# A change to a kernel

A Trainium2 kernel in raw Bass. Each change is traced through the code before it is run; then its result is given, and at the end why.

## The inputs

From the reference program:

~~~python
kernel_name = 'mk_conv_preact_d2_conv_nhwc384_r2_5b3025'
~~~

The reference program's inputs, by name, type and shape:

~~~text
x: float32 [16, 56, 56, 192]
L0_conv_A: float32 [192, 192]
L0_conv_Bm: float32 [192, 192]
L0_conv_Cm: float32 [192, 192]
L0_conv_ln1_w: float32 [192]
L0_conv_ln1_b: float32 [192]
L0_conv_ln2_w: float32 [192]
L0_conv_ln2_b: float32 [192]
L0_conv_W1: float32 [192, 768]
L0_conv_b1: float32 [768]
L0_conv_W2: float32 [768, 192]
L0_conv_b2: float32 [192]
L1_conv_qkv_w: float32 [576, 192]
L1_conv_qkv_b: float32 [576]
L1_conv_proj_w: float32 [192, 192]
L1_conv_proj_b: float32 [192]
L1_conv_rpb_table: float32 [169, 12]
~~~

## The kernel

This version passes the check below. Parts that the changes do not touch are left out, as marked.

~~~python
from contextlib import ExitStack
import numpy as np
import concourse.bass as bass
from concourse import mybir
fp32 = mybir.dt.float32
f32r = mybir.dt.float32r
ALU = mybir.AluOpType
ACT = mybir.ActivationFunctionType
AX = mybir.AxisListType
IMGS, SIDE, C = 16, 56, 192
WS = 7
CELLS = SIDE // WS
WINS = CELLS * CELLS
T = WS * WS
SHIFT = 3
GROUPS, CG = 32, C // 32
HID = 4 * C
HEADS, HD = 12, 16
P = 128
CB = C - P
JP = HEADS // 2
NT = IMGS // 2
TPC = 4
CHUNKS = NT // TPC
NTOK = TPC * P
FT = HID // P
STEPS = T * CHUNKS
GN_EPS = LN_EPS = 1e-5
UNITS = CELLS * IMGS
SLOT = 64
UP = CELLS // 2
CROW = CELLS + 2
def cell_tokens():
    return [(int(i < SHIFT), int(j < SHIFT), i, j) for i in range(WS) for j in range(WS)]
def upto(engine, semaphore, count):
    if isinstance(count, int) and count <= 0:
        return
    engine.wait_ge(semaphore, count)
def build(nc, x, A, Bm, Cm, ln1, ln2, W1, b1, W2, b2,
          qkvT, qkv_b, projT, proj_b, rpb, image_mean, identity, onehot, shift_mask, group_of, out):
    top = ExitStack()
    def sem(name):
        return top.enter_context(nc.semaphore(name))
    with top:
        x1_cells = nc.dram_tensor("x1_cells", [CROW, IMGS, CROW, T, C], fp32).ap()
        TH = P // GROUPS
        def keep(name, shape):
            return top.enter_context(nc.sbuf_tensor(name, shape, fp32))
        ident = keep("ident", [P, P])
        img_mean = keep("img_mean", [P, 2])
        neg_half = keep("neg_half", [P, TPC])
        acc_x = keep("acc_x", [P, NT, C])
        acc_x2 = keep("acc_x2", [P, NT, C])
        class Split:
            def __init__(self, ctx, name, cols):
                self.parts = [ctx.enter_context(nc.sbuf_tensor(f"{name}_{k}", [P, cols], f32r))
# ... lines 57 to 61 left out
        with ExitStack() as ctx:
            def sb(name, shape, dt=fp32, where=ctx):
                return where.enter_context(nc.sbuf_tensor(name, shape, dt))
            def ps(name, shape, where=ctx):
                return where.enter_context(nc.psum_tensor(name, shape, fp32))
            R1 = sb("R1", [P, NT, C])
            M1 = sb("M1", [P, NT, C])
            W_B, W_A, W_C = (Split(ctx, name, C) for name in ("wB", "wA", "wC"))
# ... lines 70 to 75 left out
            WEIGHT_LOADS = 11
            with ExitStack() as pre:
                XS = 3
# ... lines 79 to 102 left out
                def _(sp):
                    for k in range(NT):
                        if k >= XS:
                            sp.wait_ge(s_bn, k - XS + 1)
                        sp.dma_start(xs[k % XS][:, :, :], x[k]).then_inc(s_xs[k % XS], 16)
                @block.scalar
                def _(act):
                    for dst, src in ((ident[:, :], identity), (img_mean[:, :], image_mean),
                                     (raw_2[:, :, :], W2.rearrange("(f p) n -> p f n", p=P)),
                                     (b2b[:, :], b2.partition_broadcast(P)),
                                     (l1[:, :, :], ln1), (l2[:, :, :], ln2), (b1c[:, :], b1)):
                        act.dma_start(dst, src).then_inc(s_w, 16)
                    for raw, src in ((raw_B, Bm), (raw_A, A), (raw_C, Cm), (raw_1, W1)):
                        act.dma_start(raw[:, :, :], src.rearrange("(k p) n -> p k n", p=P)).then_inc(s_w, 16)
                    act.wait_ge(s_fold, 1)
                    for full, parts in ((fold_B, W_B), (raw_A, W_A), (raw_C, W_C), (fold_1, W_1)):
                        for t in range(2):
                            act.activation(parts.parts[2 * t][:, :], full[:, t, :], ACT.Copy)
                    act.activation(w2[:, :, 0, :], raw_2[:, :, :], ACT.Copy).then_inc(s_wh, 1)
                @block.gpsimd
                def _(pool):
                    pool.memset(acc_x[:, :, :], 0.0)
                    pool.memset(acc_x2[:, :, :], 0.0)
                    pool.memset(neg_half[:, :], -0.5).then_inc(s_i0, 1)
                    pool.wait_ge(s_i0, 1)
                    pool.wait_ge(s_wh, 1)
                    for full, parts in ((fold_B, W_B), (raw_A, W_A), (raw_C, W_C), (fold_1, W_1)):
                        for t in range(2):
                            pool.tensor_tensor(parts.parts[2 * t + 1][:, :], full[:, t, :],
                                               parts.parts[2 * t][:, :], ALU.subtract)
                    pool.tensor_tensor(w2[:, :, 1, :], raw_2[:, :, :], w2[:, :, 0, :], ALU.subtract)
                    pool.wait_ge(s_fold, 11)
                    pool.tensor_tensor(gtab[:, 0, :, :], gvar[:, :, :],
                                       neg_half[:, :].rearrange("p (a b) -> p a b", a=2), ALU.pow).then_inc(s_pow, 1)
# ... lines 137 to 187 left out
                def _(pe):
                    pe.wait_ge(s_w, 16 * WEIGHT_LOADS)
                    rows = (P, CB)
                    for m in range(2):
                        for t in range(2):
                            pe.matmul(ps_g[0:rows[m], m:m + 1], raw_B[0:rows[t], t, P * m:P * m + rows[m]],
                                      l1[0:rows[t], t, 1:2], start=(t == 0), stop=(t == 1))
                    for f in range(FT):
                        for t in range(2):
                            last = pe.matmul(ps_g[:, 8 + f:9 + f], raw_1[0:rows[t], t, P * f:P * (f + 1)],
                                             l2[0:rows[t], t, 1:2], start=(t == 0), stop=(t == 1))
                    last.then_inc(s_sum, 1)
                    pe.wait_ge(s_fold, 7)
                    for a in range(2):
                        for h in range(2):
                            last = pe.matmul(ps_h[:, 4 * a + 2 * h:4 * a + 2 * h + 2],
                                             pm[:, a, P * h:P * (h + 1)], img_mean[:, :], start=True, stop=True)
                    last.then_inc(s_sum, 1)
                    pe.wait_ge(s_fold, 13)
                    for a in range(2):
                        for h in range(2):
                            last = pe.matmul(ps_g[:, 256 * a + P * h:256 * a + P * (h + 1)],
                                             gwide[:, 4 * a + 2 * h:4 * a + 2 * h + 2, :].rearrange("p q w -> p (q w)"),
                                             ident[:, :], start=True, stop=True)
                    last.then_inc(s_sum, 1)
# ... lines 213 to 224 left out
            LO_DVE, LO_POOL = (0, 1, 4, 5), (2, 3)
# ... lines 226 to 258 left out
            STORES = 16 * 2 * (TPC + 3)
# ... lines 260 to 271 left out
            def _(sp):
                def slot(t, c):
                    n = CHUNKS * t + c
                    if there(n + 2):
                        upto(sp, s_res, n + 1)
                        sp.dma_start(xt[c][:, :, :],
                                     x[TPC * c:TPC * (c + 1), :, bass.ds(t + 1, 1), :]
                                     .rearrange("k p t c -> p k (t c)")).then_inc(s_x[c], 16)
                    if there(n - 1):
                        d, u = (1 - c), (t if c else t - 1)
                        i = u // WS
                        a, b = (WS + SHIFT - 1 - i) // WS, (WS + SHIFT - 1 - u % WS) // WS
                        sp.wait_ge(s_init, 1)
                        sp.wait_ge(s_x1, n)
                        for q in range(2):
                            imgs = slice(2 * TPC * d + q, 2 * TPC * (d + 1), 2)
                            base = q * WINS
                            rows, cols = bass.ds(1 - a, CELLS), bass.ds(1 - b, CELLS)
                            row, col = bass.ds(CELLS + 1 - a, 1), bass.ds(CELLS + 1 - b, 1)
                            parts = [(x1[d][base:base + WINS, k, :],
                                      x1_cells[rows, imgs.start + 2 * k, cols, bass.ds(u, 1), :]
                                      .rearrange("r w t c -> r w (t c)")) for k in range(TPC)]
                            parts += [(x1[d][base:base + CELLS, :, :],
                                       x1_cells[row, imgs, cols, bass.ds(u, 1), :]
                                       .rearrange("r k w t c -> (r w) k (t c)")),
                                      (x1[d][base:base + WINS:CELLS, :, :],
                                       x1_cells[rows, imgs, col, bass.ds(u, 1), :]
                                       .rearrange("r k w t c -> (r w) k (t c)")),
                                      (x1[d][base:base + 1, :, :],
                                       x1_cells[row, imgs, col, bass.ds(u, 1), :]
                                       .rearrange("r k w t c -> (r w) k (t c)"))]
                            for src, dst in parts:
                                sp.dma_start(dst, src).then_inc(s_st[d], 16)
                slots(sp, slot)
                for d in range(2):
                    sp.wait_ge(s_st[d], STORES * T)
            @block.scalar
            def _(act):
                act.wait_ge(s_init, 1)
                def upper_parts(hi, full):
                    act.activation(hi[:, 0, :], full[:, 0, :], ACT.Copy)
                    return act.activation(hi[0:CB, 1, :], full[0:CB, 1, :], ACT.Copy)
                def slot(t, c):
                    n = CHUNKS * t + c
                    if there(n + 1):
                        d = 1 - c
                        act.wait_ge(s_scan, n + 2)
                        upto(act, s_cm, n)
                        for k, rows in enumerate((P, CB)):
                            last = act.activation(h_hi[d][0:rows, k, :], ps_h[0:rows, k, :], ACT.Identity,
                                                  bias=hbias[0:rows, k:k + 1])
                        last.then_inc(s_hh, 1)
                    if there(n):
                        act.wait_ge(s_t2, n + 1)
                        upper_parts(y_hi, ps_g).then_inc(s_yh, 1)
                    if there(n):
                        for f in range(FT):
                            act.wait_ge(s_w1, FT * n + f + 1)
                            if f == 0:
                                upto(act, s_w2, n)
                            elif f >= 4:
                                act.wait_ge(s_gld, len(LO_DVE) * n + LO_DVE.index(f - 4) + 1)
                            act.activation(gF[f % 4][:, :], ps_g[:, f % 2, :], ACT.Gelu,
                                           bias=b1f[:, f:f + 1]).then_inc(s_gelu, 1)
                            for g in range(max(f - 1, 0), f + (f == FT - 1)):
                                act.wait_ge(s_gelu, FT * n + g + 1)
                                act.activation(g_hi[:, g, :], gF[g % 4][:, :], ACT.Copy).then_inc(s_gh, 1)
                    if there(n + 2):
                        act.wait_ge(s_t1, n + 3)
                        upto(act, s_scan, n + 1)
                        upper_parts(xn_hi[c], ps_h).then_inc(s_xh, 1)
                slots(act, slot)
# ... lines 344 to 545 left out
        bias_tab = [[top.enter_context(nc.sbuf_tensor(f"bias_{r}{k}", [P, HEADS, T], fp32)) for k in range(2)]
                    for r in range(2)]
        with ExitStack() as ctx:
            def sb(name, shape, dt=fp32):
                return ctx.enter_context(nc.sbuf_tensor(name, shape, dt))
            def ps(name, shape):
                return ctx.enter_context(nc.psum_tensor(name, shape, fp32))
            NG = NT * GROUPS
            RPB = (2 * WS - 1) ** 2
            hot0, hot1 = sb("hot0", [P, T, T]), sb("hot1", [RPB - P, T, T])
            tab0, tab1 = sb("tab0", [P, HEADS]), sb("tab1", [RPB - P, HEADS])
            mask = sb("mask", [P, 4, T])
            pm2 = sb("pm2", [P, 2, NG])
# ... lines 559 to 562 left out
            PARAMS = 7
            params = sb("params", [P, IMGS, PARAMS])
            base = sb("base", [P, HEADS, T])
            MB = 512 // HEADS
            s_l = sem("tables_loaded")
            s_v2, s_p2, s_m2 = sem("gn2_steps"), sem("gn2_rstd"), sem("gn2_sums")
            s_e2, s_sh2, s_q2 = sem("gn2_by_channel"), sem("gn2_shifts"), sem("gn2_shifts_projected")
            s_par = sem("unit_parameters_ready")
            s_b2 = sem("bias_gathered")
            NW = 2 * UP
            T2 = 2 * T
            UW = UP * T2
            PA = P // (2 * HD)
            JB = JP // 2
            HB = HEADS // 3
            QB = 256
            W_QKV = Split(ctx, "wqkv", 3 * C)
            raw = sb("raw_qkv", [P, 2, 3 * C])
            wp = sb("wp", [P, 2, C])
            bqkv = sb("bqkv", [P, 5])
            pbb = sb("pbb", [P, C])
            xb = [sb(f"xb{b}", [P, UP, C]) for b in range(2)]
            par = [sb(f"par{b}", [P, PARAMS]) for b in range(2)]
            vb = [sb(f"vb{b}", [P, 2]) for b in range(2)]
            rs = [sb(f"rs{b}", [P, UP, C]) for b in range(2)]
            yo = [sb(f"yo{b}", [P, UP, C]) for b in range(2)]
            x_hi, x_lo = sb("x_hi", [P, 2, UW], f32r), sb("x_lo", [P, UW], f32r)
            Q = [sb(f"Q{b}", [P, 2, NW, SLOT]) for b in range(2)]
            K = sb("K", [P, 2, NW, T])
            Kp = [sb(f"Kp{b}", [P, 2, HB, NW, T]) for b in range(2)]
            V = sb("V", [P, UP, C])
            Vx = [sb(f"Vx{b}", [P, NW, 2 * HD * JP]) for b in range(2)]
            L = [sb(f"L{b}", [P, HEADS, T]) for b in range(UP)]
            E = [sb(f"E{b}", [P, HEADS, T]) for b in range(UP)]
            mx = [sb(f"mx{b}", [P, HEADS]) for b in range(UP)]
            sm = [sb(f"sm{b}", [P, HEADS]) for b in range(UP)]
            ri = [sb(f"ri{b}", [P, HEADS]) for b in range(UP)]
            PT = [sb(f"PT{b}", [P, JP, T2]) for b in range(2)]
            oT = [[sb(f"oT{b}{p}", [P, 2, T2]) for p in range(UP)] for b in range(2)]
            ps_s = ps("ps_s", [P, 2, 512])
            ps_t = ps("ps_t", [P, 2, 512])
            ps_v = ps("ps_v", [P, 512])
            OUT0, TURN, QK, VAL, OUT1 = 0, 1, 3, 6, 8
            banks = [ps(f"ps_w{b}", [P, 512]) for b in range(3)]
            def ps_w(task):
                return banks[task % 3]
            ps_m, ps_b, ps_e, ps_q = banks[0], ps_s, banks[1], banks[2]
            def s_block(b):
                return ps_s[:, :, :].rearrange("p a (b n) -> p (a b) n", n=QB)[:, b, 0:HB * T]
            def v_sum(half):
                return ps_w(VAL + half)[0:T2, 0:2 * C].rearrange("p (a c) -> p a c", a=2)
            def copied(engine, i, c):
                v = 2 * i + c + 1
                if not isinstance(v, int) or v >= 1:
                    engine.wait_ge(s_vx[c], 16 * V_SPREADS * (i + 1))
            s_w3, s_i3 = sem("attention_weights_loaded"), sem("attention_init")
            s_pad, s_tabs = sem("attention_pads_set"), sem("tables_done")
            s_xb = [sem(f"unit_loaded{b}") for b in range(2)]
            s_vb = sem("value_bias_kept")
            s_tx, s_xh, s_xl = sem("unit_transposed"), sem("unit_upper_parts"), sem("unit_lower_parts")
            s_ws3 = sem("attention_weights_upper_parts")
            s_qk, s_qkm, s_qb = sem("queries_keys_summed"), sem("queries_keys_masked"), sem("queries_b_masked")
            s_kp = [sem(f"keys_spread{b}") for b in range(2)]
            s_v, s_vc = sem("v_summed"), [sem(f"v_copied{half}") for half in range(2)]
            s_vx = [sem(f"v_spread{b}") for b in range(2)]
            s_sc, s_lg, s_mx = sem("scores_summed"), sem("logits"), sem("row_maxima")
            s_sub, s_sbp = sem("maxima_off_first_heads"), sem("maxima_off_last_heads")
            HS = HEADS // 2
            s_ex, s_sm, s_ri, s_nm = sem("exponentials"), sem("row_sums"), sem("row_reciprocals"), sem("probabilities")
            s_pt, s_ptc = sem("probs_transposed"), sem("probs_copied")
            s_pv, s_o = sem("values_summed"), sem("heads_ready")
            s_pj, s_yo = sem("projected"), sem("unit_out_ready")
            s_rs = sem("unit_residual")
            s_so = [sem(f"unit_stored{b}") for b in range(2)]
            LOADS = 1 + 1
            WEIGHT_LOADS3 = 5
            K_SPREADS = 2 * HB
            CHUNK_OF = (1, 2, 0)
            V_SPREADS = 2 * 2
            block = ctx.enter_context(nc.Block())
            def units(engine, slot):
                last_row = IMGS * (CELLS - 1)
# ... lines 645 to 649 left out
                with engine.Fori(last_row // 2, UNITS // 2 - 1) as i:
                    slot(i, 0, 1)
                    slot(i, 1, 1)
                for u in (UNITS - 2, UNITS - 1, UNITS):
                    slot(u // 2, u % 2, 1)
            def is_unit(u):
                return not isinstance(u, int) or 0 <= u < UNITS
            def lagged(u, c, p):
                return (u, c, p - 2) if p >= 2 else (u - 1, 1 - c, p + 2)
            def key_block(b):
                return (64 * (b // 2), b % 2)
            @block.sync
            def _(sp):
                for dst, src in ((hot0[:, :, :], onehot[0:P]), (hot1[:, :, :], onehot[P:RPB]),
                                 (groups[:, :], group_of), (tab0[:, :], rpb[0:P]), (tab1[:, :], rpb[P:RPB]), (mask[:, :, :], shift_mask)):
                    sp.dma_start(dst, src).then_inc(s_l, 16)
                for dst, src in ((raw[:, :, :], qkvT.rearrange("(k p) n -> p k n", p=P)),
                                 (wp[:, 0, :], projT[0:P]), (wp[0:CB, 1, :], projT[P:C]),
                                 (bqkv[:, :], qkv_b),
                                 (pbb[:, :], proj_b.partition_broadcast(P))):
                    sp.dma_start(dst, src).then_inc(s_w3, 16)
                sp.wait_ge(s_par, 1)
                x1_rows = x1_cells.rearrange("r k w t c -> (r k) w t c")
                def load(i, c):
                    u = 2 * i + c
                    src = x1_rows[bass.ds(u + IMGS, 1), 1:1 + NW, :, :].rearrange("u (p w) t c -> (u w t) p c", w=2)
                    sp.dma_start(xb[c][0:T2, :, :], src).then_inc(s_xb[c], 16)
                    sp.dma_start(par[c][:, :], params[:, bass.ds(u % IMGS, 1), :].rearrange("p u s -> p (u s)"))\
                      .then_inc(s_xb[c], 16)
                def slot(i, c, r):
                    u = 2 * i + c
                    if is_unit(u + 2):
                        upto(sp, s_rs, u + 1)
                        upto(sp, s_vb, u + 1)
                        load(i + 1, c)
                    if is_unit(u + 1):
                        d = 1 - c
                        sp.wait_ge(s_qkm, 3 * (u + 1) + 1)
                        for k, count in ((1, CB), (0, P)):
                            if k == 0:
                                sp.wait_ge(s_qkm, 3 * (u + 1) + 2)
                            for e in range(HB):
                                rows = slice(e, count, HB)
                                sp.dma_start(Kp[d][rows, k, e, :, :], K[rows, k, :, :]).then_inc(s_kp[d], 16)
                        for half in range(2):
                            sp.wait_ge(s_vc[half], u + 2)
                        for w in range(2):
                            for e in range(2):
                                sp.dma_start(Vx[d][T * e:T * (e + 1), w:NW:2, JP * HD * e:JP * HD * (e + 1)],
                                             V[T * w:T * (w + 1), :, JP * HD * e:JP * HD * (e + 1)])\
                                  .then_inc(s_vx[d], 16)
                    if is_unit(u - 1):
                        d = 1 - c
                        sp.wait_ge(s_yo, 2 * u)
                        sp.dma_start(out[bass.ds(u - 1, 1), :, :, :, :].rearrange("u p w t c -> (u w t) p c"),
                                     yo[d][0:T2, :, :]).then_inc(s_so[d], 16)
                units(sp, slot)
                for d in range(2):
                    sp.wait_ge(s_so[d], 16 * UNITS // 2)
            @block.gpsimd
            def _(pool):
# ... lines 711 to 725 left out
                def norm(u, p):
# ... lines 727 to 729 left out
                    pool.tensor_tensor(e, e, ri[p][:, :].unsqueeze(2).to_broadcast([P, HEADS, T]), ALU.mult)\
                        .then_inc(s_nm, 1)
                def less_max(u, p):
                    pool.wait_ge(s_mx, UP * u + p + 1)
                    l = L[p][:, HS:HEADS, :]
                    pool.tensor_tensor(l, l, mx[p][:, HS:HEADS].unsqueeze(2).to_broadcast([P, HEADS - HS, T]),
                                       ALU.subtract).then_inc(s_sbp, 1)
                def slot(i, c, r):
                    u = 2 * i + c
                    for p in range(UP):
# ... lines 740 to 750 left out
                        if is_unit(u + 1) and p == 3:
                            v, d = u + 1, 1 - c
                            pool.wait_ge(s_qkm, 3 * v + 3)
                            pool.wait_ge(s_qb, v + 1)
                            upto(pool, s_o, UP * (v - 1))
                            pool.tensor_tensor(vb[d][:, :], par[d][:, 5:7], bqkv[:, 3:5], ALU.add).then_inc(s_vb, 1)
                units(pool, slot)
            @block.scalar
            def _(act):
# ... lines 760 to 772 left out
                def evacuated(i, c, step):
                    v, d, m = 2 * i + c + 1, 1 - c, CHUNK_OF[step]
                    full = ps_w(QK + step)[:, 0:UW].rearrange("p (w t) -> p w t", t=T)
                    act.wait_ge(s_qk, 3 * v + step + 1)
                    if m == 0:
                        upto(act, s_sc, UP * (v - 1))
                        last = act.activation(Q[d][:, 0, :, 0:T], full, ACT.Identity, bias=par[d][:, 2:3])
                    else:
                        rows, k = (CB, 1) if m == 1 else (P, 0)
                        if m == 1 and (not isinstance(v, int) or v >= 1):
                            act.wait_ge(s_kp[1 - d], 16 * K_SPREADS * (i + 1))
                        last = act.activation(K[0:rows, k, :, :], full[0:rows], ACT.Identity,
                                              bias=par[d][0:rows, 2 + m:3 + m])
                    last.then_inc(s_qkm, 1)
                def slot(i, c, r):
                    u = 2 * i + c
                    nxt = is_unit(u + 1)
                    for p in range(UP):
                        pu, pp = (u, p - 1) if p else (u - 1, UP - 1)
                        if is_unit(pu):
                            k = UP * u + p - 1
                            act.wait_ge(s_sub, k + 1)
                            act.wait_ge(s_sbp, k + 1)
                            upto(act, s_pt, k - 3)
                            act.activation(E[pp][:, :, :], L[pp][:, :, :], ACT.Exp).then_inc(s_ex, 1)
                        if nxt and p == 2:
                            evacuated(i, c, 1)
                        lu, lc, lp = lagged(u, c, p)
                        k = UP * u + p - 2
                        if is_unit(lu):
                            act.wait_ge(s_pt, k + 1)
                            upto(act, s_pv, k - 1)
                            act.activation(PT[lp % 2][0:T2, :, :].rearrange("p (a b) (w t) -> p a (b w) t", a=2, w=2),
                                           ps_t[0:T2, :, 0:JB * P].rearrange("p a (n t) -> p a n t", t=SLOT)[:, :, :, 0:T],
                                           ACT.Copy).then_inc(s_ptc, 1)
                        if nxt and p == 1:
                            evacuated(i, c, 0)
                        if nxt and p == 2:
                            evacuated(i, c, 2)
                        if nxt and p == 3:
                            act.wait_ge(s_v, 2 * (u + 1) + 2)
                            copied(act, i, c)
                            act.activation(V[0:T2, 2:4, :], v_sum(1), ACT.Copy).then_inc(s_vc[1], 1)
                        if nxt and p == 0:
                            upper(i, c, 0)
                        if is_unit(lu):
                            act.wait_ge(s_pv, k + 1)
                            upto(act, s_pj, 2 * (lu - 1))
                            act.wait_ge(s_vb, lu + 1)
                            for h, rows in enumerate((P, CB)):
                                last = act.activation(oT[lc][lp][0:rows, h, :], ps_v[0:rows, h * T2:(h + 1) * T2],
                                                      ACT.Identity, bias=vb[lc][0:rows, h:h + 1])
                            last.then_inc(s_o, 1)
                        if nxt and p == 0:
                            upper(i, c, 1)
                units(act, slot)
            @block.vector
            def _(dve):
                done = [0]
# ... lines 832 to 886 left out
                def lower(i, c, h):
                    v, rows = 2 * i + c + 1, slice(0, CB if h else P)
                    dve.wait_ge(s_xh, 2 * v + h + 1)
                    dst = x_lo[:, :] if h == 0 else x_hi[CB:P, 1, :]
                    dve.scalar_tensor_tensor(out=dst, in0=ps_w(TURN + h)[rows, 0:UW], scalar=par[1 - c][rows, h:h + 1],
                                             in1=x_hi[rows, h, :], op0=ALU.mult, op1=ALU.subtract).then_inc(s_xl, 1)
                def queries_b(i, c):
                    v = 2 * i + c + 1
                    full = ps_w(QK)[:, 0:UW].rearrange("p (w t) -> p w t", t=T)
                    dve.wait_ge(s_qk, 3 * v + 1)
                    upto(dve, s_sc, UP * (v - 1))
                    dve.tensor_scalar(Q[1 - c][0:CB, 1, :, 0:T], full[CB:P], par[1 - c][CB:P, 3:4], None,
                                      ALU.add).then_inc(s_qb, 1)
                def finish(i, c, half):
                    v, d = 2 * i + c - 1, 1 - c
                    dve.wait_ge(s_pj, 2 * v + half + 1)
                    if half == 0:
                        dve.wait_ge(s_rs, v + 1)
                        upto(dve, s_so[d], 16 * (i if c else i - 1))
                    ab = slice(2 * half, 2 * half + 2)
                    full = ps_w(OUT1 if half else OUT0)[0:T2, 0:2 * C].rearrange("p (a c) -> p a c", a=2)
                    dve.tensor_tensor(yo[d][0:T2, ab, :], full, rs[d][0:T2, ab, :], ALU.add).then_inc(s_yo, 1)
                def slot(i, c, r):
                    u = 2 * i + c
                    nxt = is_unit(u + 1)
                    for p in range(UP):
                        k = UP * u + p
                        pu, pp = (u, p - 1) if p else (u - 1, UP - 1)
                        if is_unit(u):
                            dve.wait_ge(s_sc, k + 1)
                            tab = bias_tab[r][p // (UP - 1)][:, :, :].rearrange("p (a h) m -> p a (h m)", a=3)
                            dve.scalar_tensor_tensor(out=L[p][:, :, :].rearrange("p (a h) m -> p a (h m)", a=3),
                                                     in0=s_block(slice(0, 3)), scalar=HD ** -0.5,
                                                     in1=tab, op0=ALU.mult, op1=ALU.add).then_inc(s_lg, 1)
                            dve.wait_ge(s_lg, k + 1)
                            dve.tensor_reduce(mx[p][:, :], L[p][:, :, :], AX.X, ALU.max).then_inc(s_mx, 1)
                        if is_unit(pu):
                            dve.wait_ge(s_ex, k)
                            dve.tensor_reduce(sm[pp][:, :], E[pp][:, :, :], AX.X, ALU.add).then_inc(s_sm, 1)
                            dve.wait_ge(s_sm, k)
                            dve.reciprocal(ri[pp][:, :], sm[pp][:, :]).then_inc(s_ri, 1)
                        if is_unit(u):
                            dve.wait_ge(s_mx, k + 1)
                            l = L[p][:, 0:HS, :]
                            dve.tensor_tensor(l, l, mx[p][:, 0:HS].unsqueeze(2).to_broadcast([P, HS, T]),
                                              ALU.subtract).then_inc(s_sub, 1)
                        if is_unit(u - 1) and p == 0:
                            finish(i, c, 0)
                        if nxt and p == 0:
                            lower(i, c, 0)
                            lower(i, c, 1)
                        if nxt and p == 1:
                            queries_b(i, c)
                        if nxt and p == 2:
                            dve.wait_ge(s_v, 2 * (u + 1) + 1)
                            copied(dve, i, c)
                            dve.tensor_copy(V[0:T2, 0:2, :], v_sum(0)).then_inc(s_vc[0], 1)
                        if is_unit(u - 1) and p == 3:
                            finish(i, c, 1)
                units(dve, slot)
            @block.tensor
            def _(pe):
# ... lines 949 to 955 left out
                pe.wait_ge(s_v2, 6)
                for h, rows in enumerate((P, CB)):
                    last = pe.matmul(ps_e[0:rows, 2 * IMGS * h:2 * IMGS * (h + 1)], groups[:, P * h:P * h + rows],
                                     tab2[:, :, :].rearrange("g a i -> g (a i)"), start=True, stop=True)
                last.then_inc(s_e2, 1)
                pe.wait_ge(s_w3, 16 * WEIGHT_LOADS3)
                pe.wait_ge(s_sh2, 1)
                for k in range(3 + JP):
                    if k < 3:
                        rows, col, pick = slice(0, P), IMGS * k, slice(P * k, P * (k + 1))
                    else:
                        row, j = 2 * HD * ((k - 3) % PA), k - 3
                        rows, col, pick = slice(row, row + 2 * HD), IMGS * (3 + j // PA), slice(2 * C + j, 3 * C, JP)
                    for h, count in enumerate((P, CB)):
                        last = pe.matmul(ps_q[rows, col:col + IMGS], raw[0:count, h, pick], shift2[0:count, h, :],
                                         start=(h == 0), stop=(h == 1))
                last.then_inc(s_q2, 1)
                for m in range(T):
                    dst = ps_b[0:T, m // MB, (m % MB) * HEADS:(m % MB + 1) * HEADS]
                    pe.matmul(dst, hot0[:, m, :], tab0[:, :], start=True, stop=False)
                    last = pe.matmul(dst, hot1[:, m, :], tab1[:, :], start=False, stop=True)
                last.then_inc(s_b2, 1)
                pe.wait_ge(s_w3, 16 * WEIGHT_LOADS3)
                pe.wait_ge(s_i3, 1)
                pe.wait_ge(s_tabs, 1)
                pe.wait_ge(s_pad, 2)
                def turn(i, c, h):
                    v, d = 2 * i + c + 1, 1 - c
                    if h == 0:
                        pe.wait_ge(s_xb[d], 16 * LOADS * (i + c + 1))
                        upto(pe, s_vc[1], v)
                    else:
                        if isinstance(v, int):
                            upto(pe, s_yo, 2 * (v - 2))
                    rows = CB if h else P
                    for p in range(UP):
                        last = pe.transpose(ps_w(TURN + h)[0:rows, T2 * p:T2 * (p + 1)],
                                            xb[d][0:T2, p, P * h:P * h + rows], ident[0:T2, 0:T2])
                    last.then_inc(s_tx, 1)
                def project(i, c, step):
                    v, m = 2 * i + c + 1, CHUNK_OF[step]
                    if step == 0:
                        pe.wait_ge(s_xl, 2 * v + 2)
                        upto(pe, s_yo, 2 * (v - 2) + 1)
                    terms = W_QKV.terms(x_hi, x_lo, slice(P * m, P * (m + 1)))
                    for k, (w, x) in enumerate(terms):
                        last = pe.matmul(ps_w(QK + step)[:, 0:UW], w, x, start=(k == 0), stop=(k == len(terms) - 1))
                    last.then_inc(s_qk, 1)
                def values(i, c, half):
                    v = 2 * i + c + 1
                    pe.wait_ge(s_qkm, 3 * v + half + 1)
                    if half == 0:
                        pe.wait_ge(s_qb, v + 1)
                    for a in range(2):
                        p = 2 * half + a
                        terms = W_QKV.terms(x_hi, x_lo, slice(2 * C, 3 * C), lambda t: t[:, T2 * p:T2 * (p + 1)])
                        for k, (w, x) in enumerate(terms):
                            last = pe.matmul(ps_w(VAL + half)[0:T2, C * a:C * (a + 1)], x, w,
                                             start=(k == 0), stop=(k == len(terms) - 1))
                    last.then_inc(s_v, 1)
                def mix(i, c, half):
                    v, d = 2 * i + c - 1, 1 - c
                    pe.wait_ge(s_o, UP * v + 2 * half + 2)
                    if not is_unit(v + 2):
                        pe.wait_ge(s_vc[0], UNITS)
                        pe.wait_ge(s_yo, 2 * v)
                    elif half == 0:
                        pe.wait_ge(s_vc[0], v + 2)
                    else:
                        pe.wait_ge(s_qkm, 3 * (v + 2) + 3)
                    for a in range(2):
                        p = 2 * half + a
                        for k in range(2):
                            last = pe.matmul(ps_w(OUT1 if half else OUT0)[0:T2, C * a:C * (a + 1)],
                                             oT[d][p][:, k, :], wp[:, k, :], start=(k == 0), stop=(k == 1))
                    last.then_inc(s_pj, 1)
                def slot(i, c, r):
                    u = 2 * i + c
                    v = u + 1
                    nxt = is_unit(v)
                    for p in range(UP):
                        lu, lc, lp = lagged(u, c, p)
                        if is_unit(u):
                            k = UP * u + p
                            if isinstance(u, int):
                                upto(pe, s_lg, k)
                            for w, b in ((0, 0), (0, 2), (1, 0), (1, 2), (0, 1), (1, 1)):
                                row, chunk = key_block(b)
                                rows = slice(row, row + HB * HD)
                                last = pe.matmul(s_block(b)[SLOT * w:SLOT * (w + 1)], Q[c][rows, chunk, 2 * p + w, :],
                                                 Kp[c][rows, chunk, :, 2 * p + w, :], start=True, stop=True)
                            last.then_inc(s_sc, 1)
                        if is_unit(lu):
                            k = UP * u + p - 2
                            pe.wait_ge(s_nm, k + 1)
                            upto(pe, s_ptc, k)
                            for j in range(JP):
                                last = pe.transpose(ps_t[0:T2, j // JB, P * (j % JB):P * (j % JB + 1)],
                                                    E[lp][:, 2 * j:2 * j + 2, :].rearrange("p h m -> p (h m)"),
                                                    ident[:, :])
                            last.then_inc(s_pt, 1)
                        if is_unit(u - 1) and p == 0:
                            mix(i, c, 0)
                        if nxt:
                            if p == 1:
                                project(i, c, 0)
                            if p == 2:
                                project(i, c, 2)
                            if p == 3:
                                values(i, c, 1)
                        if nxt and p == 0:
                            turn(i, c, 0)
                        if nxt and p == 1:
                            project(i, c, 1)
                        if nxt and p == 2:
                            values(i, c, 0)
                        if is_unit(lu):
                            k = UP * u + p - 2
                            if is_unit(u):
                                pe.wait_ge(s_lg, UP * u + p + 1)
                            if p == 0 and nxt:
                                upto(pe, s_yo, 2 * (u - 1))
                            pe.wait_ge(s_ptc, k + 1)
                            if lp == 0:
                                pe.wait_ge(s_vx[lc], 16 * V_SPREADS * (i + 1))
                            upto(pe, s_o, k)
                            for w in range(2):
                                for j in range(JP):
                                    row, col = 2 * HD * (j % PA), T2 * (j // PA) + T * w
                                    last = pe.matmul(ps_v[row:row + 2 * HD, col:col + T],
                                                     Vx[lc][0:T2, 2 * lp + w, j:2 * HD * JP:JP],
                                                     PT[lp % 2][0:T2, j, T * w:T * (w + 1)],
                                                     start=True, stop=True)
                            last.then_inc(s_pv, 1)
                        if nxt and p == 0:
                            turn(i, c, 1)
                        if nxt and p == 3:
                            pe.wait_ge(s_qkm, 3 * (u + 1) + 3)
                            pe.wait_ge(s_qb, u + 2)
                            pe.wait_ge(s_kp[1 - c], 16 * K_SPREADS * (i + c + 1))
                        if is_unit(u - 1) and p == 3:
                            mix(i, c, 1)
                units(pe, slot)
def by_window(a):
    a = np.asarray(a).reshape(NT, 2, CELLS, WS, CELLS, WS, C)
    return np.ascontiguousarray(a.transpose(0, 1, 2, 4, 3, 5, 6).reshape(NT, P, T, C))
def by_column(*vectors, rows):
    return np.ascontiguousarray(np.stack([np.asarray(v).reshape(-1, rows).T for v in vectors], 2))
def from_units(a):
    tok = np.array(cell_tokens())
    row = (WS * (np.arange(CELLS)[:, None] + tok[:, 0]) + tok[:, 2]) % SIDE
    col = (WS * (np.arange(CELLS)[:, None] + tok[:, 1]) + tok[:, 3]) % SIDE
    a = np.asarray(a).reshape(CELLS, IMGS, CELLS, T, C)
    y = np.empty((IMGS, SIDE, SIDE, C), a.dtype)
    y[np.arange(IMGS)[None, :, None, None], row[:, None, None, :], col[None, None, :, :]] = a
    return y
def shape_constants():
    f = np.float32
    part = np.arange(P)
    image_mean = (part[:, None] // WINS == np.arange(2)).astype(f) / WINS
    tok = np.array(cell_tokens())
    yi = WS * tok[:, 0] + tok[:, 2] - SHIFT
    xi = WS * tok[:, 1] + tok[:, 3] - SHIFT
    rel = (yi[:, None] - yi[None, :] + WS - 1) * (2 * WS - 1) + xi[:, None] - xi[None, :] + WS - 1
    onehot = np.zeros(((2 * WS - 1) ** 2, T, T), f)
    onehot[rel.T, np.arange(T)[:, None], np.arange(T)[None, :]] = 1
    mask = np.zeros((P, 2, 2, T), f)
    for r in range(2):
        for k in range(2):
            for w in range(2):
                apart = np.zeros((T, T), bool)
                if r:
                    apart |= tok[:, None, 0] != tok[None, :, 0]
                if k and w:
                    apart |= tok[:, None, 1] != tok[None, :, 1]
                mask[SLOT * w:SLOT * w + T, r, k] = np.where(apart, -100.0, 0.0)
    group_of = (np.arange(C)[None, :] // CG == np.arange(GROUPS)[:, None]).astype(f)
    return {"image_mean": image_mean, "group_of": group_of, "identity": np.eye(P, dtype=f),
            "onehot": onehot, "shift_mask": mask.reshape(P, 4, T)}
def kernel(**inputs):
    import concourse.bacc as bacc
    from concourse.bass_utils import run_bass_kernel_spmd
    def plain(name):
        return np.ascontiguousarray(inputs[name])
    arrays = {"x": by_window(inputs["x"])}
    twice = np.r_[0:C, P:C]
    for name in ("W2", "b2"):
        arrays[name] = plain("L0_conv_" + name)
    for name in ("A", "Bm", "Cm", "W1"):
        arrays[name] = np.ascontiguousarray(np.asarray(inputs["L0_conv_" + name])[twice])
    for name in ("ln1", "ln2"):
        arrays[name] = by_column(*(np.asarray(inputs[f"L0_conv_{name}_{k}"])[twice] for k in "wb"), rows=P)
    arrays["b1"] = by_column(inputs["L0_conv_b1"], rows=P)[:, :, 0]
    def by_dimension(block):
        return CB * block + np.array([HD * e + d for d in range(HD) for e in range(CB // HD)])
    first, second = np.r_[by_dimension(0), by_dimension(2)], by_dimension(1)
    by_parity = np.array([HD * (2 * j + e) + d for e in range(2) for d in range(HD) for j in range(JP)])
    columns = np.r_[first, C + second, second, C + first, 2 * C + by_parity]
    arrays["qkvT"] = np.ascontiguousarray(np.asarray(inputs["L1_conv_qkv_w"]).T[twice][:, columns])
    biases = np.r_[columns[0:2 * C], 2 * C:3 * C, 2 * C + P:3 * C]
    arrays["qkv_b"] = by_column(np.asarray(inputs["L1_conv_qkv_b"])[biases], rows=P)[:, :, 0]
    arrays["projT"] = np.ascontiguousarray(np.asarray(inputs["L1_conv_proj_w"]).T)
    arrays["proj_b"] = plain("L1_conv_proj_b")
    arrays["rpb"] = plain("L1_conv_rpb_table")
    arrays.update(shape_constants())
    nc = bacc.Bacc("TRN2", target_bir_lowering=False, num_devices=1)
    args = {n: nc.dram_tensor("in_" + n, a.shape, fp32, kind="ExternalInput").ap() for n, a in arrays.items()}
    out = nc.dram_tensor("out", (UNITS, UP, 2, T, C), fp32, kind="ExternalOutput").ap()
    build(nc, **args, out=out)
    r = run_bass_kernel_spmd(nc, [{"in_" + n: a for n, a in arrays.items()}], core_ids=[0])
    return from_units(r.results[0]["out"])
~~~

## The check

Each version is built for the chip and then run in the instruction-level simulator with its race detector on. The run must end, and the outputs must be finite and agree with the reference within bounds. A version can fail by a data race, a semaphore race, a deadlock, NaN or inf, wrong values, a read of memory that it has not written, or a refusal by the build. The simulator fills memory that was never written with NaN and refuses most reads of bytes that still belong to an earlier tile. The race detector takes semaphore waits and drains, with what follows from them, as order. Queue order serves between TensorE's matmuls and transposes, except in the row-tile case below; on another engine it does not order a compute instruction's write after an earlier compute instruction's read, whatever the distance. It also counts as data races, when nothing orders them, two engines on one PSUM bank and 32-partition quadrant, reads included; two matmuls from different row tiles of one tiling mode into one bank and quadrant; and two Pool instructions in which different Q7 cores both read or both write the same 16 partitions, the cores being counted from each operand's start partition. A wait on an engine's compute instruction covers its earlier compute instructions. Most reads of SBUF or PSUM bytes last written under another tensor's name are refused, padding included.

## Change 1, to the kernel above

~~~diff
--- before.py
+++ after.py
@@ -19,6 +19,7 @@
 P = 128
 CB = C - P
 JP = HEADS // 2
+PAIR_AT = (0, 4, 2, 1, 5, 3)
 NT = IMGS // 2
 TPC = 4
 CHUNKS = NT // TPC
@@ -574,8 +575,8 @@
             UW = UP * T2
             PA = P // (2 * HD)
             JB = JP // 2
-            HB = HEADS // 3
-            QB = 256
+            HB = 2
+            SB = HEADS // 2 * T
             W_QKV = Split(ctx, "wqkv", 3 * C)
             raw = sb("raw_qkv", [P, 2, 3 * C])
             wp = sb("wp", [P, 2, C])
@@ -607,8 +608,8 @@
             def ps_w(task):
                 return banks[task % 3]
             ps_m, ps_b, ps_e, ps_q = banks[0], ps_s, banks[1], banks[2]
-            def s_block(b):
-                return ps_s[:, :, :].rearrange("p a (b n) -> p (a b) n", n=QB)[:, b, 0:HB * T]
+            def s_pair(j):
+                return ps_s[:, 2 * j // JP, T2 * (j % (JP // 2)):T2 * (j % (JP // 2) + 1)]
             def v_sum(half):
                 return ps_w(VAL + half)[0:T2, 0:2 * C].rearrange("p (a c) -> p a c", a=2)
             def copied(engine, i, c):
@@ -625,7 +626,7 @@
             s_kp = [sem(f"keys_spread{b}") for b in range(2)]
             s_v, s_vc = sem("v_summed"), [sem(f"v_copied{half}") for half in range(2)]
             s_vx = [sem(f"v_spread{b}") for b in range(2)]
-            s_sc, s_lg, s_mx = sem("scores_summed"), sem("logits"), sem("row_maxima")
+            s_scx, s_sc, s_lg, s_mx = sem("scores_first_rows_summed"), sem("scores_summed"), sem("logits"), sem("row_maxima")
             s_sub, s_sbp = sem("maxima_off_first_heads"), sem("maxima_off_last_heads")
             HS = HEADS // 2
             s_ex, s_sm, s_ri, s_nm = sem("exponentials"), sem("row_sums"), sem("row_reciprocals"), sem("probabilities")
@@ -656,8 +657,8 @@
                 return not isinstance(u, int) or 0 <= u < UNITS
             def lagged(u, c, p):
                 return (u, c, p - 2) if p >= 2 else (u - 1, 1 - c, p + 2)
-            def key_block(b):
-                return (64 * (b // 2), b % 2)
+            def pair_rows(g):
+                return slice(2 * HD * (g % PA), 2 * HD * (g % PA + 1)), g // PA
             @block.sync
             def _(sp):
                 for dst, src in ((hot0[:, :, :], onehot[0:P]), (hot1[:, :, :], onehot[P:RPB]),
@@ -802,8 +803,8 @@
                         if is_unit(lu):
                             act.wait_ge(s_pt, k + 1)
                             upto(act, s_pv, k - 1)
-                            act.activation(PT[lp % 2][0:T2, :, :].rearrange("p (a b) (w t) -> p a (b w) t", a=2, w=2),
-                                           ps_t[0:T2, :, 0:JB * P].rearrange("p a (n t) -> p a n t", t=SLOT)[:, :, :, 0:T],
+                            act.activation(PT[lp % 2][0:T2, :, :].rearrange("p j (w t) -> p w j t", w=2),
+                                           ps_t[0:T2, :, 0:JP * SLOT].rearrange("p w (j t) -> p w j t", t=SLOT)[:, :, :, 0:T],
                                            ACT.Copy).then_inc(s_ptc, 1)
                         if nxt and p == 1:
                             evacuated(i, c, 0)
@@ -914,9 +915,9 @@
                         pu, pp = (u, p - 1) if p else (u - 1, UP - 1)
                         if is_unit(u):
                             dve.wait_ge(s_sc, k + 1)
-                            tab = bias_tab[r][p // (UP - 1)][:, :, :].rearrange("p (a h) m -> p a (h m)", a=3)
-                            dve.scalar_tensor_tensor(out=L[p][:, :, :].rearrange("p (a h) m -> p a (h m)", a=3),
-                                                     in0=s_block(slice(0, 3)), scalar=HD ** -0.5,
+                            tab = bias_tab[r][p // (UP - 1)][:, :, :].rearrange("p (a h) m -> p a (h m)", a=2)
+                            dve.scalar_tensor_tensor(out=L[p][:, :, :].rearrange("p (a h) m -> p a (h m)", a=2),
+                                                     in0=ps_s[:, :, 0:SB], scalar=HD ** -0.5,
                                                      in1=tab, op0=ALU.mult, op1=ALU.add).then_inc(s_lg, 1)
                             dve.wait_ge(s_lg, k + 1)
                             dve.tensor_reduce(mx[p][:, :], L[p][:, :, :], AX.X, ALU.max).then_inc(s_mx, 1)
@@ -979,6 +980,13 @@
                 pe.wait_ge(s_i3, 1)
                 pe.wait_ge(s_tabs, 1)
                 pe.wait_ge(s_pad, 2)
+                def scores(c, p, places):
+                    for j in places:
+                        rows, chunk = pair_rows(PAIR_AT[j])
+                        for w in range(2):
+                            last = pe.matmul(s_pair(j)[SLOT * w:SLOT * (w + 1)], Q[c][rows, chunk, 2 * p + w, :],
+                                             Kp[c][rows, chunk, :, 2 * p + w, :], start=True, stop=True)
+                    return last
                 def turn(i, c, h):
                     v, d = 2 * i + c + 1, 1 - c
                     if h == 0:
@@ -1035,25 +1043,14 @@
                     nxt = is_unit(v)
                     for p in range(UP):
                         lu, lc, lp = lagged(u, c, p)
+                        between = is_unit(u - 1) if p == 0 else nxt
                         if is_unit(u):
-                            k = UP * u + p
-                            if isinstance(u, int):
-                                upto(pe, s_lg, k)
-                            for w, b in ((0, 0), (0, 2), (1, 0), (1, 2), (0, 1), (1, 1)):
-                                row, chunk = key_block(b)
-                                rows = slice(row, row + HB * HD)
-                                last = pe.matmul(s_block(b)[SLOT * w:SLOT * (w + 1)], Q[c][rows, chunk, 2 * p + w, :],
-                                                 Kp[c][rows, chunk, :, 2 * p + w, :], start=True, stop=True)
-                            last.then_inc(s_sc, 1)
-                        if is_unit(lu):
-                            k = UP * u + p - 2
-                            pe.wait_ge(s_nm, k + 1)
-                            upto(pe, s_ptc, k)
-                            for j in range(JP):
-                                last = pe.transpose(ps_t[0:T2, j // JB, P * (j % JB):P * (j % JB + 1)],
-                                                    E[lp][:, 2 * j:2 * j + 2, :].rearrange("p h m -> p (h m)"),
-                                                    ident[:, :])
-                            last.then_inc(s_pt, 1)
+                            if p == 0:
+                                pe.wait_ge(s_qkm, 3 * u + 3)
+                                pe.wait_ge(s_qb, u + 1)
+                                pe.wait_ge(s_kp[c], 16 * K_SPREADS * (i + 1))
+                            upto(pe, s_lg, UP * u + p)
+                            scores(c, p, (0, 3, 1, 4)).then_inc(s_scx, 1)
                         if is_unit(u - 1) and p == 0:
                             mix(i, c, 0)
                         if nxt:
@@ -1063,16 +1060,31 @@
                                 project(i, c, 2)
                             if p == 3:
                                 values(i, c, 1)
+                        if is_unit(lu):
+                            pe.wait_ge(s_nm, UP * u + p - 1)
+                            upto(pe, s_ptc, UP * u + p - 2)
+                        if is_unit(u) and between:
+                            pe.wait_ge(s_scx, UP * u + p + 1)
+                            scores(c, p, (2, 5)).then_inc(s_sc, 1)
+                        if is_unit(lu):
+                            for j in range(JP):
+                                for w in range(2):
+                                    rows = slice(SLOT * w, SLOT * (w + 1))
+                                    last = pe.transpose(ps_t[0:T2, w, SLOT * j:SLOT * (j + 1)],
+                                                        E[lp][rows, 2 * j:2 * j + 2, :].rearrange("p h m -> p (h m)"),
+                                                        ident[rows, rows])
+                            last.then_inc(s_pt, 1)
                         if nxt and p == 0:
                             turn(i, c, 0)
+                        if is_unit(u) and not between:
+                            pe.wait_ge(s_scx, UP * u + p + 1)
+                            scores(c, p, (2, 5)).then_inc(s_sc, 1)
                         if nxt and p == 1:
                             project(i, c, 1)
                         if nxt and p == 2:
                             values(i, c, 0)
                         if is_unit(lu):
                             k = UP * u + p - 2
-                            if is_unit(u):
-                                pe.wait_ge(s_lg, UP * u + p + 1)
                             if p == 0 and nxt:
                                 upto(pe, s_yo, 2 * (u - 1))
                             pe.wait_ge(s_ptc, k + 1)
@@ -1081,18 +1093,15 @@
                             upto(pe, s_o, k)
                             for w in range(2):
                                 for j in range(JP):
-                                    row, col = 2 * HD * (j % PA), T2 * (j // PA) + T * w
+                                    g = PAIR_AT[j]
+                                    row, col = 2 * HD * (g % PA), T2 * (g // PA) + T * w
                                     last = pe.matmul(ps_v[row:row + 2 * HD, col:col + T],
-                                                     Vx[lc][0:T2, 2 * lp + w, j:2 * HD * JP:JP],
+                                                     Vx[lc][0:T2, 2 * lp + w, g:2 * HD * JP:JP],
                                                      PT[lp % 2][0:T2, j, T * w:T * (w + 1)],
                                                      start=True, stop=True)
                             last.then_inc(s_pv, 1)
                         if nxt and p == 0:
                             turn(i, c, 1)
-                        if nxt and p == 3:
-                            pe.wait_ge(s_qkm, 3 * (u + 1) + 3)
-                            pe.wait_ge(s_qb, u + 2)
-                            pe.wait_ge(s_kp[1 - c], 16 * K_SPREADS * (i + c + 1))
                         if is_unit(u - 1) and p == 3:
                             mix(i, c, 1)
                 units(pe, slot)
@@ -1146,9 +1155,8 @@
     for name in ("ln1", "ln2"):
         arrays[name] = by_column(*(np.asarray(inputs[f"L0_conv_{name}_{k}"])[twice] for k in "wb"), rows=P)
     arrays["b1"] = by_column(inputs["L0_conv_b1"], rows=P)[:, :, 0]
-    def by_dimension(block):
-        return CB * block + np.array([HD * e + d for d in range(HD) for e in range(CB // HD)])
-    first, second = np.r_[by_dimension(0), by_dimension(2)], by_dimension(1)
+    by_dimension = np.array([2 * HD * g + HD * e + d for g in range(JP) for d in range(HD) for e in range(2)])
+    first, second = by_dimension[0:P], by_dimension[P:C]
     by_parity = np.array([HD * (2 * j + e) + d for e in range(2) for d in range(HD) for j in range(JP)])
     columns = np.r_[first, C + second, second, C + first, 2 * C + by_parity]
     arrays["qkvT"] = np.ascontiguousarray(np.asarray(inputs["L1_conv_qkv_w"]).T[twice][:, columns])
@@ -1156,7 +1164,7 @@
     arrays["qkv_b"] = by_column(np.asarray(inputs["L1_conv_qkv_b"])[biases], rows=P)[:, :, 0]
     arrays["projT"] = np.ascontiguousarray(np.asarray(inputs["L1_conv_proj_w"]).T)
     arrays["proj_b"] = plain("L1_conv_proj_b")
-    arrays["rpb"] = plain("L1_conv_rpb_table")
+    arrays["rpb"] = np.ascontiguousarray(plain("L1_conv_rpb_table")[:, [2 * g + e for g in PAIR_AT for e in range(2)]])
     arrays.update(shape_constants())
     nc = bacc.Bacc("TRN2", target_bir_lowering=False, num_devices=1)
     args = {n: nc.dram_tensor("in_" + n, a.shape, fp32, kind="ExternalInput").ap() for n, a in arrays.items()}
~~~

### Trace

1. Hunks in order.
 - `PAIR_AT = (0, 4, 2, 1, 5, 3)`: maps a place to a pair of heads.
 - `HB` goes 4 to 2, so `Kp` shrinks and `K_SPREADS` becomes 4. `SB` = 294 replaces `QB`.
 - `s_pair(j)` replaces `s_block` on `ps_s`.
 - New semaphore `s_scx`. `pair_rows` replaces `key_block`.
 - ACT reads `ps_t` as (w, j, t) and writes `PT` as (j, w, t).
 - DVE reads `ps_s[:, :, 0:SB]`.
 - PE: `scores` in two parts; transposes split by window; waits moved or removed; value matmuls indexed by g.
 - Host: q/k column order and `rpb` column order.

2. Do the projected columns still match the slices? `by_dimension` runs g, d, e, so row 32g+2d+e holds dimension 32g+16e+d. `first` has 128 rows (g 0..3) and `second` 64 (g 4, 5). `columns` keeps its sizes, so chunk 0 is Q first, chunk 1 is K second then Q second, chunk 2 is K first. `pair_rows(5)` gives rows 32:64 of chunk 1, inside the 64 written. The spread `rows = slice(e, count, HB)` with HB=2 selects head parity e, so each `Kp` column block e keeps only that head's rows. The other rows rely on zeros set in left-out lines; the whole-tensor shape follows HB. The biases use `columns` too and follow.

3. Place order downstream. Place j=1 is pair 4, heads 8 and 9. `rpb` columns 2 and 3 are heads 8 and 9. `s_pair(1)` is bank 0, columns 98:196; `L` heads 2:4 come from the same columns, since 294 = 3×98. `s_pair(3)` is bank 1, column 0, matching `L` head 6. The mask carries no head index. For values, `Vx[..., g:192:6]` picks (e, d) of pair g, against `PT[:, j]`, and the result lands at row 32(g%4), column 98(g//4)+49w. That is the old location of pair g, so `oT` and `wp` agree.

4. Do different row tiles meet in a `ps_s` bank? The page on PSUM in the Trainium skill says different row tiles must not write one bank and quadrant at the same time. First part, places 0, 3, 1, 4: pairs 0, 1, 4, 5, row tiles 0, 32, 0, 32, banks 0, 1, 0, 1. Each bank sees one row tile. Second part, places 2 and 5: pairs 2 and 3, row tiles 64 and 96, banks 0 and 1. These follow row tiles 0 and 32 in the same banks, but `pe.wait_ge(s_scx, UP * u + p + 1)` stands before both copies of that call. The increment sits on the last matmul of the first part; the skill's tensor page says matmuls complete in program order, and the check counts a wait as covering earlier ones.

5. Next step's first part returns to row tile 0 in bank 0. `upto(pe, s_lg, UP * u + p)` requires the DVE logits of step k-1, which waited for `s_sc` at k. Both earlier parts and the read are ordered. At u=0, p=0 the count is 0; the earlier `ps_b` use of those banks is covered by `pe.wait_ge(s_tabs, 1)`.

6. Split transposes: w=0 uses rows 0:64 into bank 0 of `ps_t`, w=1 uses rows 64:128 into bank 1. Row tile and bank never mix, within a step or across steps. Shapes: [64, 98] in, `ident[rows, rows]` an identity block on the same partitions, [98, 64] out; six use 384 of 512 columns. ACT reads columns 0:49 of each 64, all written. `PT` as (w, j, t) has equal extents on both sides. Pad rows of `E` were read by the full-height transposes already, and `Q` has 64 padded columns, so scores cover all 128 partitions.

7. Operand legality: K=32, M=64 at start partitions 0, 32, 64, 96 and outputs at 0 and 64. The tensor page allows row starts at each of these. DVE takes one PSUM input, `ps_s`, with `tab` in SBUF.

8. Removed waits. The PE wait on `s_lg` at k+1 guarded `ps_s` for the next step; step 5 replaces it. The p==3 waits on `s_qkm`, `s_qb`, `s_kp` reappear at p==0 as `3 * u + 3`, `u + 1`, and `16 * K_SPREADS * (i + 1)`. Unit 0 needs 64 on `s_kp[0]`, four DMAs of 16; unit 1 needs 64 on `s_kp[1]`. Correct.

9. Did a shared bank depend on the removed wait? `mix` 0 takes bank 0 after `s_vc[0]` at u+1; `turn` 0 bank 1 after `s_vc[1]`; `turn` 1 bank 2 after `s_yo` at 2(u-1), waited before the value matmuls in the loop; `project` waits `s_xl` and `s_yo`; `values` wait `s_qkm` and `s_qb`; `mix` 1 waits `s_qkm` at 3(u+1)+3. All explicit.

10. `Q` and `Kp` reuse: ACT and DVE wait `s_sc` at UP*(v-1) before rewriting `Q`; `s_sc` now sits on the second part, last in order. SP rewrites `Kp[d]` after `s_qkm` of unit u+1, produced from a `project` issued after unit u-1's scores. Ordered.

11. Can the delayed second part deadlock? It follows `s_nm` at k-1, the probabilities of step k-2. Their reciprocals come from DVE step k-1, which needs only `s_sc` of k-1. Exponentials of k-2 need `less_max` of k-2. Pool would close a cycle only if `less_max` of step k stood before `norm` of k-2; the lines deciding that are left out. The work in between, for k at p=1, is `project` 0 waiting `s_xl`, whose DVE `lower` runs in step p=0. At p=3 `values` 1 waits `s_qkm` 3v+2, which ACT posts at p=2 before the `PT` copy. No printed cycle.

12. Ends: at u=0, p=0 `between` is false and the part runs after `turn` 0, whose waits concern unit 0's finished values. At u=127, p=1..3 it runs after the transposes. At u=128 no scores run, and transposes drain with `s_nm` 511 and 512. `s_scx` gets one increment per step and is waited on by PE alone.

13. The forecast is a pass. The riskiest new access is places 2 and 5 writing other row tiles into the score banks, closed by the wait on `s_scx`. The residual doubt is Pool's unseen order of `norm` and `less_max`.

Verdict before the run: it passes the check (chance of passing: 82 in 100).

### Result

The version passed the check. It also gave the right result on a Trainium2 chip.

## Why change 1 passed

A near version failed with a data race:

~~~text
PsumBankConflict: PSUM bank conflict (core 0): PE WRITE(ps_s) and the earlier PE WRITE(ps_s) both use PSUM bank 0, partitions 0-31, and nothing orders them: the earlier instruction is PE instruction #13338 and engine PE is only synchronized with PE instructions through #13313. PSUM collision: two Tensor Engine matmuls from different row tiles (stationary operands at SBUF partitions 0 and 64, tiling mode 32x64) write the same PSUM bank quadrant (partitions 0-63 and 0-63) without ordering. The PE array runs different row tiles of one tiling mode concurrently; on trn2 this is NRT error 1004 (PSUM_COLLISION) at 4 or more fp32 columns per matmul and silently wrong sums at 1-2 columns.
[cut]
~~~

From that version to this one (the hunks that bear on the fault; 2 others are left out):

~~~diff
--- before.py
+++ after.py
@@ -627,5 +627,5 @@
             s_v, s_vc = sem("v_summed"), [sem(f"v_copied{half}") for half in range(2)]
             s_vx = [sem(f"v_spread{b}") for b in range(2)]
-            s_sc, s_lg, s_mx = sem("scores_summed"), sem("logits"), sem("row_maxima")
+            s_scx, s_sc, s_lg, s_mx = sem("scores_first_rows_summed"), sem("scores_summed"), sem("logits"), sem("row_maxima")
             s_sub, s_sbp = sem("maxima_off_first_heads"), sem("maxima_off_last_heads")
             HS = HEADS // 2
@@ -1044,22 +1044,12 @@
                     for p in range(UP):
                         lu, lc, lp = lagged(u, c, p)
+                        between = is_unit(u - 1) if p == 0 else nxt
                         if is_unit(u):
-                            k = UP * u + p
-                            if isinstance(u, int):
-                                upto(pe, s_lg, k)
-                            scores(c, p, (0, 3, 1, 4))
-                        if is_unit(lu):
-                            k = UP * u + p - 2
-                            pe.wait_ge(s_nm, k + 1)
-                            upto(pe, s_ptc, k)
-                            for j in range(JP):
-                                for w in range(2):
-                                    rows = slice(SLOT * w, SLOT * (w + 1))
-                                    last = pe.transpose(ps_t[0:T2, w, SLOT * j:SLOT * (j + 1)],
-                                                        E[lp][rows, 2 * j:2 * j + 2, :].rearrange("p h m -> p (h m)"),
-                                                        ident[rows, rows])
-                            last.then_inc(s_pt, 1)
-                        if is_unit(u):
-                            scores(c, p, (2, 5)).then_inc(s_sc, 1)
+                            if p == 0:
+                                pe.wait_ge(s_qkm, 3 * u + 3)
+                                pe.wait_ge(s_qb, u + 1)
+                                pe.wait_ge(s_kp[c], 16 * K_SPREADS * (i + 1))
+                            upto(pe, s_lg, UP * u + p)
+                            scores(c, p, (0, 3, 1, 4)).then_inc(s_scx, 1)
                         if is_unit(u - 1) and p == 0:
                             mix(i, c, 0)
@@ -1071,6 +1061,23 @@
                             if p == 3:
                                 values(i, c, 1)
+                        if is_unit(lu):
+                            pe.wait_ge(s_nm, UP * u + p - 1)
+                            upto(pe, s_ptc, UP * u + p - 2)
+                        if is_unit(u) and between:
+                            pe.wait_ge(s_scx, UP * u + p + 1)
+                            scores(c, p, (2, 5)).then_inc(s_sc, 1)
+                        if is_unit(lu):
+                            for j in range(JP):
+                                for w in range(2):
+                                    rows = slice(SLOT * w, SLOT * (w + 1))
+                                    last = pe.transpose(ps_t[0:T2, w, SLOT * j:SLOT * (j + 1)],
+                                                        E[lp][rows, 2 * j:2 * j + 2, :].rearrange("p h m -> p (h m)"),
+                                                        ident[rows, rows])
+                            last.then_inc(s_pt, 1)
                         if nxt and p == 0:
                             turn(i, c, 0)
+                        if is_unit(u) and not between:
+                            pe.wait_ge(s_scx, UP * u + p + 1)
+                            scores(c, p, (2, 5)).then_inc(s_sc, 1)
                         if nxt and p == 1:
                             project(i, c, 1)
~~~

The riskiest place is score bank 0, which two row tiles now share. Places 0 and 1 carry pairs 0 and 4, both at SBUF rows 0:32. Place 2 carries pair 2, at rows 64:96. All three write bank 0 of `ps_s`, and for w=0 partitions 0:64.

The rule is stated in the check and in the message, and the PSUM page of the Trainium skill agrees: matmuls from different row tiles of one tiling mode may not write one bank and quadrant unordered. Queue order on TensorE is not enough there.

The near version called `scores(c, p, (0, 3, 1, 4))` without an increment, then issued the transposes and `scores(c, p, (2, 5))`. Its `s_nm` wait concerned an earlier step. The message reports rows 0 and 64, mode 32x64 and bank 0, with PE synchronized only through #13313 while the earlier write is #13338. The pair is likely place 0 or 1 against place 2; the message names `ps_s` but no place.

Here the first part ends in `.then_inc(s_scx, 1)`, and each of the two calls for places 2 and 5 follows `pe.wait_ge(s_scx, UP * u + p + 1)`. The return to rows 0 in the next step is ordered by `upto(pe, s_lg, UP * u + p)`, since those logits waited for `s_sc`.

The trace in hindsight. The forecast was right. Step 4 decided it: places, row tiles, banks and the `s_scx` wait all recount correctly, and step 5 closes the next step's return.

Step 11 is false in "needs only `s_sc` of k-1": at that step DVE also runs `dve.wait_ge(s_ex, k)`, which comes to k-1. Step 12 is false in "whose waits concern unit 0's finished values": `turn` with h == 0 also waits for unit 1's load, `s_xb[d]` at 32.

Step 11 left the order of `norm` and `less_max` open because those lines are left out, and step 2 took the zeros in `Kp` from left-out lines. The simulator pass settles both for the simulated run; the stated chip run gave the right result.

To carry over. When matmuls are regrouped so that stationary operands at different row starts share a PSUM bank and quadrant, list row tile and bank per matmul and look for a semaphore wait on the earlier group, both within a step and on the return in the next.
